# A change to a kernel

A Trainium2 kernel in raw Bass. Each change is traced through the code before it is run; then its result is given, and at the end why.

## The inputs

The reference program's inputs, by name, type and shape:

~~~text
x: float32 [8, 512, 256]
cond_1024: float32 [8, 256]
mask_BxS_bk1: bool [8, 512]
L0_cond_Wq: float32 [256, 256]
L0_cond_bq: float32 [256]
L0_cond_Wk: float32 [256, 256]
L0_cond_bk: float32 [256]
L0_cond_Wv: float32 [256, 256]
L0_cond_bv: float32 [256]
L0_cond_Wo: float32 [256, 256]
L0_cond_bo: float32 [256]
L0_cond_Wln1: float32 [256, 512]
L0_cond_bln1: float32 [512]
L0_cond_Wln2: float32 [256, 512]
L0_cond_bln2: float32 [512]
L0_cond_W1: float32 [256, 1024]
L0_cond_b1: float32 [1024]
L0_cond_W2: float32 [1024, 256]
L0_cond_b2: float32 [256]
L1_cond_W_mod: float32 [256, 1536]
L1_cond_b_mod: float32 [1536]
L1_cond_W_qkv: float32 [256, 3072]
L1_cond_W_out: float32 [1024, 256]
L1_cond_b_out: float32 [256]
L1_cond_W1: float32 [256, 1024]
L1_cond_b1: float32 [1024]
L1_cond_W2: float32 [1024, 256]
L1_cond_b2: float32 [256]
L2_cond_qkv_w: float32 [768, 256]
L2_cond_qkv_b: float32 [768]
L2_cond_proj_w: float32 [256, 256]
L2_cond_proj_b: float32 [256]
L2_cond_fc1_w: float32 [1024, 256]
L2_cond_fc1_b: float32 [1024]
L2_cond_fc2_w: float32 [256, 1024]
L2_cond_fc2_b: float32 [256]
L2_cond_ada_w: float32 [1536, 256]
L2_cond_ada_b: float32 [1536]
L3_cond_norm1_w: float32 [256]
L3_cond_norm1_b: float32 [256]
L3_cond_norm2_w: float32 [256]
L3_cond_norm2_b: float32 [256]
L3_cond_adaln1_W: float32 [256, 768]
L3_cond_adaln1_b: float32 [768]
L3_cond_adaln2_W: float32 [256, 768]
L3_cond_adaln2_b: float32 [768]
L3_cond_in_proj_W: float32 [256, 1024]
L3_cond_conv_w: float32 [512, 1, 4]
L3_cond_conv_b: float32 [512]
L3_cond_x_proj_W: float32 [512, 80]
L3_cond_dt_proj_W: float32 [16, 512]
L3_cond_dt_proj_b: float32 [512]
L3_cond_A_log: float32 [512, 32]
L3_cond_Dp: float32 [512]
L3_cond_out_proj_W: float32 [512, 256]
L3_cond_w1: float32 [256, 384]
L3_cond_w2: float32 [256, 384]
L3_cond_w3: float32 [384, 256]
~~~

## The kernel

This version passes the check below. Parts that the changes do not touch are left out, as marked.

~~~python
import concourse.bass as bass
from concourse import mybir
import math
from contextlib import ExitStack
from dataclasses import dataclass
FP32 = mybir.dt.float32
FP32R = mybir.dt.float32r
BF16 = mybir.dt.bfloat16
U8 = mybir.dt.uint8
ALU = mybir.AluOpType
ACT = mybir.ActivationFunctionType
AX = mybir.AxisListType
P = 128
B, T, D = 8, 512, 256
TT = T // P
DC = D // P
# ... lines 17 to 22 left out
Q_PART = (0, 0, 1, 1, 0, 2)
K_PART = (0, 1, 0, 1, 2, 0)
HD = 16
# ... lines 26 to 32 left out
NJ = 2
HB = P // NJ
DTL = NS
TAPS = 4
HID = (int(2 / 3 * 2 * D) + 63) // 64 * 64
HC = HID // P
# ... lines 39 to 54 stand in the diff
        self.nc, self.tag = nc, tag
        self.region = {name: n for n, (_, _, names) in enumerate(regions) for name in names.split()}
        self.next = [start for start, _, _ in regions]
        self.end = [end for _, end, _ in regions]
    def __call__(self, name, shape, dt):
        size = (math.prod(shape[1:]) * (2 if dt == BF16 else 4) + 31) // 32 * 32
        n = self.region[name]
# ... lines 62 to 64 left out
        return self.nc.alloc_sbuf_tensor_at(f"{self.tag}_{name}", shape, dt, offset=offset)
def nothing(*_):
    return None
@dataclass
class First:
# ... lines 70 to 72 left out
    rstd: object
    stats: object
    scaled: object
    xn: object
# ... lines 77 to 101 left out
    def transpose(self, nc, pe, ident, c, to):
        if c == 0:
            pe.wait_ge(*self.S.at("xn", TT))
        for t in range(TT):
            last = nc.tensor.transpose(to[:, t * P:(t + 1) * P], self.xn[:, t, c * P:(c + 1) * P], ident[:, :])
        last.then_inc(self.S["hT_filled"], 1)
    def modulate(self, nc, act, c, of):
        if c == 0:
            act.wait_ge(*self.S.at("cur_ahead", 1))
        act.wait_ge(*self.S.at("hT_filled", c + 1))
        nc.scalar.activation(self.hT[:, c, :], of, ACT.Identity, bias=self.cur[:, self.shift + c:self.shift + c + 1],
# ... lines 113 to 119 left out
LN_SEMS = ["cur_ahead", "stats", "aggr", "var_eps", "rstd", "xn", "hT_filled", "hT"]
class Norm:
    def __init__(self, sb, S, ident, half, eps):
        self.S, self.ident, self.half, self.eps = S, ident, half, eps
        self.st = sb("ln_stats", [P, 2, TT, 6], FP32)
        self.mv = sb("ln_mean_var", [P, 2, TT, 2], FP32)
        self.ve = sb("ln_var_eps", [P, 2, TT], FP32)
        self.rs = sb("ln_rstd", [P, 2, TT], FP32)
        self.xn = sb("ln_xn", [P, TT, D], FP32)
    def vector(self, nc, dve, x, n):
        self.stats(nc, dve, x, n)
        self.scaled(nc, dve, x, n)
    def stats(self, nc, dve, x, n):
        S = self.S
        for t in range(TT):
            nc.vector.bn_stats(self.st[:, n, t, :], x[:, t, :]).then_inc(S["stats"], 1)
        dve.wait_ge(*S.at("stats", TT * (n + 1)))
        for t in range(TT):
            nc.vector.bn_aggr(self.mv[:, n, t, :], self.st[:, n, t, :]).then_inc(S["aggr"], 1)
    def scaled(self, nc, dve, x, n):
        S = self.S
        dve.wait_ge(*S.at("rstd", n + 1))
        if n or S.batch:
            dve.wait_ge(*S.at("hT_filled", DC * n))
        for t in range(TT):
            nc.vector.tensor_scalar(self.xn[:, t, :], x[:, t, :], self.mv[:, n, t, 0:1], self.rs[:, n, t:t + 1],
                                    ALU.subtract, ALU.mult).then_inc(S["xn"], 1)
    def gpsimd(self, nc, pool, n):
        S = self.S
        pool.wait_ge(*S.at("aggr", TT * (n + 1)))
        nc.gpsimd.tensor_scalar(self.ve[:, n, :], self.mv[:, n, :, 1], self.eps, None, ALU.add)\
            .then_inc(S["var_eps"], 1)
        pool.wait_ge(*S.at("var_eps", n + 1))
        nc.gpsimd.tensor_tensor(self.rs[:, n, :], self.ve[:, n, :], self.half[:, :], ALU.pow).then_inc(S["rstd"], 1)
    def tensor(self, nc, pe, n, banks):
        S = self.S
        pe.wait_ge(*S.at("xn", TT * (n + 1)))
        for c in range(DC):
            for t in range(TT):
                last = nc.tensor.transpose(banks[c][:, t * P:(t + 1) * P], self.xn[:, t, c * P:(c + 1) * P],
                                           self.ident[:, :])
            last.then_inc(S["hT_filled"], 1)
    def scalar(self, nc, act, n, banks, hT, cur, scale, shift):
        S = self.S
        for c in range(DC):
            act.wait_ge(*S.at("hT_filled", DC * n + c + 1))
            nc.scalar.activation(hT[:, c, :], banks[c], ACT.Identity, bias=cur[:, shift + c:shift + c + 1],
                                 scale=cur[:, scale + c:scale + c + 1]).then_inc(S["hT"], 1)
class NormAhead:
    def __init__(self, norm, consts, sb, hT, mod0, n_mod, scale, shift):
        self.norm, self.x, self.mod, self.hT = norm, consts["x"], consts["mod"], hT
        self.mod0, self.n_mod, self.scale, self.shift = mod0, n_mod, scale, shift
        self.cur = sb("cur_ahead", [P, n_mod], FP32)
    def of(self, b):
        return self.x[:, bass.ds(b, 1), :, :].rearrange("p b t d -> p (b t) d")
    def vector(self, nc, dve, b, n):
        self.stats(nc, dve, b, n)
        self.scaled(nc, dve, b, n)
    def scaled(self, nc, dve, b, n):
        self.norm.scaled(nc, dve, self.of(b), n)
    def take_columns(self, nc, dve, b):
        nc.vector.tensor_copy(self.cur[:, :], self.mod[:, bass.ds(b, 1), self.mod0:self.mod0 + self.n_mod]
                              .rearrange("p b m -> p (b m)")).then_inc(self.norm.S["cur_ahead"], 1)
    def stats(self, nc, dve, b, n):
        self.take_columns(nc, dve, b)
        self.norm.stats(nc, dve, self.of(b), n)
    def scalar(self, nc, act, n, banks):
        act.wait_ge(self.norm.S["cur_ahead"], 1)
        self.norm.scalar(nc, act, n, banks, self.hT, self.cur, self.scale, self.shift)
    def first(self, nc, banks):
        with nc.Block() as block:
            @block.gpsimd
            def _(pool):
                self.norm.gpsimd(nc, pool, 0)
            @block.vector
            def _(dve):
                self.vector(nc, dve, 0, 0)
            @block.scalar
            def _(act):
                self.scalar(nc, act, 0, banks)
            @block.tensor
            def _(pe):
                self.norm.tensor(nc, pe, 0, banks)
        nc.all_engine_barrier(sems_to_clear=self.norm.S.range)
class Gates:
    def __init__(self, nc, tag, sb, S, mod, columns):
        self.S, self.mod, self.columns = S, mod, columns
        self.rows = sb("gate_rows", [P, len(columns), D], FP32)
        self.dram = nc.dram_tensor(f"{tag}_gates_dram", (B, len(columns), D), FP32, kind="Internal").ap()
# ... lines 209 to 236 left out
def mlp_tensor(nc, pe, S, banks, hT, w1, w2, g, norm, ahead=None):
# ... lines 238 to 264 left out
class Modulation:
    FIRST, REST = range(0, MOD1), range(MOD1, MODS)
    def __init__(self, nc, consts, io, sb, banks):
        self.nc, self.io, self.c = nc, io, consts
        self.mod, self.ident, self.ones = consts["mod"], consts["ident"], consts["ones"]
        self.w = sb("mod_w", [P, DC, MODS * P], FP32)
        self.bias = sb("mod_bias", [P, MODS], FP32)
        self.nw, self.nb = sb("mod_norm_w", [P, 2 * DC], FP32), sb("mod_norm_b", [P, 2 * DC], FP32)
        self.cT, self.scT = sb("mod_cT", [P, DC, B], FP32), sb("mod_silu_cT", [P, DC, B], FP32)
        self.m8, self.v32 = sb("mask_u8", [B, T], U8), sb("mask_f32", [B, T], FP32)
        self.v16, self.bar = sb("mask_bf16", [B, T], BF16), sb("mask_bar", [B, T], BF16)
        self.ones16 = sb("ones_bf16", [1, T], BF16)
        self.acc = [bank[:, 0:MODS * B].rearrange("p (m b) -> p m b", b=B) for bank in banks]
        sem = nc.alloc_semaphore
        self.s_in, self.s_w, self.s_x = sem("mod_in"), [sem(f"mod_w{n}") for n in range(2)], [sem(f"x{n}") for n in range(3)]
        self.s_silu, self.s_filled, self.s_steps = sem("mod_silu"), [sem(f"mod_filled{n}") for n in range(2)], sem("mod_steps")
        self.s_consts, self.s_mask_in, self.s_mask, self.s_mask_out = (sem(n) for n in (
            "consts", "mask_in", "mask_steps", "mask_out"))
        self.done = 0
# ... lines 284 to 287 left out
    def load_x(self, sp, n):
        batches = (slice(0, 1), slice(1, 2), slice(2, B))[n]
# ... lines 290 to 320 left out
    def fill(self, pe, m):
        n = m >= MOD1
        part = (self.FIRST, self.REST)[n]
        if m == part.start:
# ... lines 325 to 331 left out
        if m == part.stop - 1:
# ... lines 333 to 336 left out
    def columns(self, dve, n, scales):
        nc, mod = self.nc, self.mod
        part = slice((self.FIRST, self.REST)[n].start, (self.FIRST, self.REST)[n].stop)
        dve.wait_ge(self.s_filled[n], 1)
        self.step(nc.vector.tensor_tensor(mod[:, :, part].rearrange("p b m -> p m b"), self.acc[n][:, part, :],
                                          self.bias[:, part].unsqueeze(2).broadcast_to([P, part.stop - part.start, B]),
# ... lines 343 to 369 left out
def narrow_attention_layer(nc, consts, io, tag, mod0, eps, masked, pool_of, regions):
    ident, ones, mod = consts["ident"], consts["ones"], consts["mod"]
    x = consts["x"]
# ... lines 373 to 384 left out
    SLOTS = 3 * GH
    CH = H // DC
    GATES_AT = TILES + 6
    SUMS_AT = LEAD + (NG - 1) * GT + 8
    SPREADS_AT = (SUMS_AT + 4, SUMS_AT + 6, SUMS_AT + 8)
    AHEAD_AT_UP = 7
    QK_BANKS, V_BANKS, UP_BANKS, EARLY_MAX_BANK = (7, 6, 0, 1), (2, 3), (4, 5, 2, 3), 4
# ... lines 392 to 398 stand in the diff
    if True:
        sb = Arena(nc, tag, regions)
        wq, wk, wv = (sb(f"w{n}", [P, DC, D], FP32) for n in "qkv")
        wo = sb("wo", [P, NG, D], FP32)
        w1 = sb("w1", [P, DC, MLP], FP32)
        w2 = sb("w2", [P, MC, D], FP32)
        bqk = sb("bqk", [P, 2 * DC], FP32)
# ... lines 406 to 422 left out
        scratch = nc.dram_tensor(f"{tag}_parts_dram", (DC, 2, P, SPLIT, T), BF16, kind="Internal").ap()
        psum = consts["psum"]
        bank = [psum[:, n, :] for n in range(8)]
        RING0 = 4
        LATE_RING = (6, 0, 1)
# ... lines 428 to 434 left out
        S = Semaphores(pool_of, LN_SEMS + [
# ... lines 436 to 438 left out
            "exp", "av", "oT", "sum_filled", "rec", "rec_rep", "head_filled", "oT_norm", "y_filled", "res", "up_filled", "gelu",
            "down_filled", "mlp_out", "mlp_res"], {
            "cur_ahead": 1, "stats": 2 * TT, "aggr": 2 * TT, "var_eps": 2, "rstd": 2, "xn": 2 * TT, "hT_filled": 2 * DC,
            "hT": 2 * DC, "cur": 1, "gate_rows": 16, "qk_filled": 2 * DC,
            "v_filled": 2, "qk": 2 * DC, "part1": 2 * DC, "rest": 2 * DC, "part2": 2 * DC, "part3": 2 * DC, "v": 2,
            "parts_out0": 16, "parts_out1": 16, "parts_out2": 16, "parts_out3": 16, "stacks0": 16 * 2 * len(Q_PART),
            "stacks1": 16 * 2 * len(Q_PART), "valid_in": 16, "mask_in": 32, "max_filled": TILES, "max_taken": TILES,
# ... lines 446 to 452 stand in the diff
        gates = Gates(nc, tag, sb, S, mod, [mod0 + gate1, mod0 + gate2]) if gated else None
        LOADS, LATE = 6, 5 + GH
        def load(sp):
            for to, of in ((wq, "wq"), (wk, "wk"), (wv, "wv")):
                sp.dma_start(to[:, :, :], io[tag + of].rearrange("(c p) n -> p c n", p=P)).then_inc(S["load"], 16)
            sp.dma_start(bqk[:, 0:DC], io[tag + "bq"]).then_inc(S["load"], 16)
            sp.dma_start(bqk[:, DC:2 * DC], io[tag + "bk"]).then_inc(S["load"], 16)
            sp.dma_start(bv[:, :], io[tag + "bv"].unsqueeze(0).broadcast_to([P, D])).then_inc(S["load"], 16)
        def late_sync(sp):
            for to, of in ((w1, "w1"), (w2, "w2")):
                sp.dma_start(to[:, :, :], io[tag + of].rearrange("(c p) n -> p c n", p=P)).then_inc(S["late"], 16)
            for to, of in ((bo, "bo"), (b2, "b2")):
                sp.dma_start(to[:, :], io[tag + of].unsqueeze(0).broadcast_to([P, D])).then_inc(S["late"], 16)
# ... lines 466 to 480 left out
        def stack_in(sp, c, which):
            stack, part = ((qs, Q_PART), (ks, K_PART))[which]
            sp.wait_ge(*S.at(f"parts_out{2 * c + which}", 16))
            for s, p_ in enumerate(part):
                of = scratch[c, which, :, p_, :].rearrange("(h d) t -> d h t", d=HD)
                sp.dma_start(stack[s * HD:(s + 1) * HD, c * CH:(c + 1) * CH, :], of).then_inc(S[f"stacks{c}"], 16)
# ... lines 487 to 558 left out
        def make_max_rows(dve, of, done):
# ... lines 560 to 562 left out
            nc.vector.tensor_scalar(mrow[:, 0, :], of[0:GH, :], -1.0, None, ALU.mult).then_inc(S["max_part1"], 1)
            dve.wait_ge(*S.at("max_part1", done))
            nc.vector.scalar_tensor_tensor(mrow[:, 1, :], of[0:GH, :], -1.0, mrow[:, 0, :],
# ... lines 566 to 651 left out
        def second_scalar(act):
            act.wait_ge(*S.at("cur_ahead", 2))
            ahead.scalar(nc, act, 1, bank[0:DC])
        first = First(
            S=S, load=load, sync=first_sync, rstd=lambda pool: norm.gpsimd(nc, pool, 0),
            stats=lambda dve: ahead.stats(nc, dve, 0, 0), scaled=lambda dve: ahead.scaled(nc, dve, 0, 0),
            xn=norm.xn, hT=hT, cur=ahead.cur, scale=scale1, shift=shift1,
# ... lines 659 to 665 left out
        def alone(setup):
            with nc.Block() as block:
                @block.sync
                def _(sp):
                    setup.load_first(sp)
                    load(sp)
                    setup.load_rest(sp)
                    setup.masks_out(sp)
                    first_sync(sp)
                @block.gpsimd
                def _(pool):
                    setup.constants(pool)
                    norm.gpsimd(nc, pool, 0)
                    first_gpsimd(pool)
                    second_gpsimd(pool)
                @block.vector
                def _(dve):
                    dve.wait_ge(setup.s_x[0], 16)
                    norm.stats(nc, dve, ahead.of(0), 0)
                    setup.mask_rows(dve)
                    setup.first_columns(dve)
                    ahead.take_columns(nc, dve, 0)
                    ahead.scaled(nc, dve, 0, 0)
                    first_vector_stats(dve)
                    first_vector_scaled(dve)
                    dve.wait_ge(setup.s_x[1], 16)
                    second_vector(dve)
                    first_vector_down(dve)
                    setup.rest_columns(dve)
                    dve.wait_ge(setup.s_x[2], 16)
                @block.scalar
                def _(act):
                    setup.silu(act)
                    ahead.scalar(nc, act, 0, bank[0:DC])
                    first_scalar_heads(act)
                    first_scalar_norm(act)
                    first_scalar_gelu(act)
                    second_scalar(act)
                @block.tensor
                def _(pe):
                    for m in setup.FIRST:
                        setup.fill(pe, m)
                    pe.wait_ge(setup.s_consts, 4)
                    norm.tensor(nc, pe, 0, bank[0:DC])
                    first_tensor_project(pe)
                    first_tensor_norm(pe)
                    rest = iter(setup.REST)
                    for n in range(len(setup.REST) - LEAD // 3):
                        setup.fill(pe, next(rest))
                        if n == SECOND_AT:
                            second_tensor(pe)
                    first_tensor_down(pe)
                    for n in range(LEAD):
                        first_tensor_step(pe, n)
                        if n % 3 == 2:
                            setup.fill(pe, next(rest))
                    first_tensor_end(pe)
            nc.all_engine_barrier(sems_to_clear=S.range)
        def about(b):
            return b + 1 < B, b + 2 < B, x[:, b, :, :]
        def mlp_residual(pool, x_b):
            over = lambda row: row.unsqueeze(1).broadcast_to([P, 2, D])
            for k in range(2):
                done = RES_STEPS * k - 2 * RES_STEPS
                half, x_half = tmp[:, k, :, :], x_b[:, 2 * k:2 * k + 2, :]
                pool.wait_ge(*S.at("mlp_out", k - 1))
                nc.gpsimd.tensor_tensor(half, half, over(b2[:, :]), ALU.add).then_inc(S["mlp_res"], 1)
                pool.wait_ge(*S.at("mlp_res", done + 1))
                if gated:
                    nc.gpsimd.tensor_tensor(half, half, over(gates.rows[:, 1, :]), ALU.mult).then_inc(S["mlp_res"], 1)
                    pool.wait_ge(*S.at("mlp_res", done + 2))
                nc.gpsimd.tensor_tensor(x_half, x_half, half, ALU.add).then_inc(S["mlp_res"], 1)
        def sync_batch(sp, b, F):
            more, more2, x_b = about(b)
            if b == 0:
                late_sync(sp)
            if F:
                F.load(sp)
            if more:
                valid_sync(sp, b + 1)
            for gg in range(1, NG):
                max_rows_in(sp, gg, gg)
                if gated and gg == 1:
                    if S.batch:
                        sp.wait_ge(*S.at("mlp_res", 0))
                    gates.rows_in(sp, b)
            if more:
                qkv_sync(sp, b + 1)
                max_rows_in(sp, 0, NG)
            if F:
                sp.wait_ge(*S.at("oT", NG))
                F.sync(sp)
        def gpsimd_batch(pool, b, F):
            more, more2, x_b = about(b)
            if b == 0:
                late_gpsimd(pool)
            if S.batch:
                mlp_residual(pool, x[:, b - 1, :, :])
            if F:
                F.gpsimd_begin(pool)
                F.rstd(pool)
                pool.wait_ge(*S.at("oT", NG))
                F.gpsimd_heads(pool)
            norm.gpsimd(nc, pool, 0)
            if more2:
                norm.gpsimd(nc, pool, 1)
            if F:
                F.gpsimd(pool)
                F.gpsimd_second(pool)
        def vector_batch(dve, b, F):
# ... lines 776 to 790 left out
            for n in range(LEAD, TILES + GT):
# ... lines 792 to 797 left out
                if F and n == STATS_AT:
                    F.stats(dve)
# ... lines 800 to 813 left out
            if S.batch:
                dve.wait_ge(*S.at("mlp_res", 0))
            residual(nc, dve, S, [psum[:, 2:4, 0:D], psum[:, 4:6, 0:D]], bo[:, :],
                     gates.rows[:, 0, :] if gated else None, tmp, x_b, 0, "y_filled")
            norm.stats(nc, dve, x_b, 0)
# ... lines 819 to 837 left out
                    take_v(dve, k)
                part3(dve, 2)
                part3(dve, 3)
            if more2:
                ahead.vector(nc, dve, b + 2, 1)
            if more:
                for n in range(LEAD):
# ... lines 845 to 851 stand in the diff
                F.vector_end(dve)
        def scalar_batch(act, b, F):
            more, more2, x_b = about(b)
            def head_out(gg):
                act.wait_ge(*S.at("av", TT * (gg + 1)))
                nc.scalar.activation(oT[:, gg, :], bank[7], ACT.Copy).then_inc(S["oT"], 1)
            for n in range(0, TILES, 2):
# ... lines 859 to 882 left out
            for j in range(MC):
# ... lines 884 to 886 left out
                if j == 1 and F:
                    F.scalar_gelu(act)
                act.wait_ge(*S.at("up_filled", j + 1))
                nc.scalar.activation(g[:, j, :], bank[UP_BANKS[j % 4]],
                                     ACT.Gelu_apprx_tanh if masked else ACT.Gelu,
                                     bias=b1[:, j:j + 1]).then_inc(S["gelu"], 1)
                if j + 1 == MC and more2:
# ... lines 894 to 900 stand in the diff
                                         ACT.Copy).then_inc(S["mlp_out"], 1)
            if F:
                F.scalar_end(act)
        def tensor_batch(pe, b, F):
            more, more2, x_b = about(b)
            def slot_free(pe, slot):
                of = slot - len(LATE_RING)
                rows = sum(rows_slot(gg) < of for gg in range(1, NG))
                if rows + 1 < NG and rows_slot(rows + 1) == of:
                    pe.wait_ge(*S.at("max_part2", rows + 1))
                elif of >= 0 or S.batch:
                    pe.wait_ge(*S.at("max_taken", of - rows + 1))
            def late_scores(n):
                if n == LEAD and S.batch:
                    pe.wait_ge(*S.at("mlp_out", -1))
# ... lines 916 to 931 left out
            def values(q):
# ... lines 933 to 935 left out
                if q == 0 and S.batch:
                    pe.wait_ge(*S.at("mlp_out", 0))
# ... lines 938 to 1046 left out
                                pe.wait_ge(*S.at("hT", 2 * DC))
                        early_scores(pe, early, LATER)
                        if early == FIRST_ROWS_AT:
                            pe.wait_ge(*S.at("max_taken", LATER + GT))
                            max_transposes(pe, 0, bank[EARLY_MAX_BANK])
                        early += 1
            if F:
# ... lines 1054 to 1089 stand in the diff
    shift1, scale1, gate1, shift2, scale2, gate2 = (k * DC for k in range(6))
    n_mod = 6 * DC
    PAIRS = H // 2
    UNITS = PAIRS * TT
    LEAD = 2
    EARLY = UNITS - LEAD
    RING = 4
# ... lines 1097 to 1103 left out
    JOINED = B - 1
    RES_STEPS = 3
    if True:
# ... lines 1107 to 1122 left out
        psum = consts["psum"]
        bank = [psum[:, n, :] for n in range(8)]
        S = Semaphores(pool_of, LN_SEMS + [
# ... lines 1126 to 1128 left out
            "cur_ahead": 1, "stats": 2 * TT, "aggr": 2 * TT, "var_eps": 2, "rstd": 2, "xn": 2 * TT, "hT_filled": 2 * DC,
# ... lines 1130 to 1132 left out
            "res": 2 * 2 * RES_STEPS, "up_filled": MC, "gelu": MC, "down_filled": 2})
        norm = Norm(sb, S, ident, consts["half"], eps)
        hT, hT_mlp = sb("hT", [P, DC, T], FP32), sb("hT_mlp", [P, DC, T], FP32)
        ahead = NormAhead(norm, consts, sb, hT, mod0, n_mod, scale1, shift1)
# ... lines 1137 to 1140 left out
        def load(sp):
            for to, of in ((wq, "wq"), (wk, "wk"), (wv, "wv")):
                sp.dma_start(to[:, :, :], io[tag + of].rearrange("(c p) n -> p c n", p=P)).then_inc(S["load"], 16)
        def late_sync(sp):
            for to, of in ((wo, "wo"), (w1, "w1"), (w2, "w2")):
                sp.dma_start(to[:, :, :], io[tag + of].rearrange("(c p) n -> p c n", p=P)).then_inc(S["late"], 16)
            for to, of in ((bo, "bo"), (b2, "b2")):
                sp.dma_start(to[:, :], io[tag + of].unsqueeze(0).broadcast_to([P, D])).then_inc(S["late"], 16)
# ... lines 1149 to 1163 left out
        def projected(pair, which, of):
            if which == 0:
                nc.scalar.activation(qT[:, pair % RING, :], of, ACT.Copy, scale=float(HD1) ** -0.5)\
                    .then_inc(S["proj"], 1)
            elif which == 1:
                nc.scalar.activation(kT[:, pair % RING, :], of, ACT.Copy).then_inc(S["proj"], 1)
            else:
                half = slice(pair % 2 * 2, pair % 2 * 2 + 2)
                nc.scalar.activation(v[:, pair // 2 % 2, half, :].rearrange("p t n -> p (t n)"), of, ACT.Copy)\
# ... lines 1173 to 1225 left out
        first = First(
            S=S, load=load, sync=nothing, rstd=lambda pool: norm.gpsimd(nc, pool, 0),
            stats=lambda dve: ahead.stats(nc, dve, 0, 0), scaled=lambda dve: ahead.scaled(nc, dve, 0, 0),
            xn=norm.xn, hT=hT, cur=ahead.cur, scale=scale1, shift=shift1, gpsimd=first_gpsimd,
# ... lines 1230 to 1233 left out
        def about(b):
            more = b + 1 < B
            return more, 1 if more else 0, x[:, b, :, :]
        def sync_batch(sp, b, F):
            more, n_mlp, x_b = about(b)
            if b == 0:
                late_sync(sp)
                gates.columns_out(sp)
            if S.batch:
                sp.wait_ge(*S.at("res", 0))
            gates.rows_in(sp, b)
            if F:
                sp.wait_ge(*S.at("proj", IN_LOOP))
                F.load(sp)
                sp.wait_ge(*S.at("oT", PAIRS))
                F.sync(sp)
        def gpsimd_batch(pool, b, F):
            more, n_mlp, x_b = about(b)
            for i in range(EARLY):
                if i == SCALED_AT - 1 and more:
                    norm.gpsimd(nc, pool, 0)
                if i == NEXT_SCALED_AT - 1 and F:
                    F.rstd(pool)
                pool.wait_ge(*S.at("rec", i + 1))
                normalise(i + LEAD)
            norm.gpsimd(nc, pool, n_mlp)
            if more:
                for i in range(EARLY, UNITS):
                    pool.wait_ge(*S.at("rec", i + 1))
                    normalise(i - EARLY)
            if F:
                pool.wait_ge(*S.at("oT", PAIRS))
                pool.wait_ge(*S.at("rstd", n_mlp + 1))
                F.gpsimd(pool)
                F.gpsimd_second(pool)
        def vector_batch(dve, b, F):
# ... lines 1270 to 1278 left out
            for u in range(UNITS):
# ... lines 1280 to 1290 left out
                if u == STATS_AT and more:
                    ahead.stats(nc, dve, b + 1, 0)
                if u == SCALED_AT and more:
                    ahead.scaled(nc, dve, b + 1, 0)
                if u == NEXT_STATS_AT and F:
                    dve.wait_ge(*S.at("proj", IN_LOOP))
                    F.stats(dve)
# ... lines 1298 to 1302 left out
            norm.stats(nc, dve, x_b, n_mlp)
# ... lines 1304 to 1316 left out
        def scalar_batch(act, b, F):
# ... lines 1318 to 1327 left out
            for u in range(UNITS):
# ... lines 1329 to 1341 left out
                if u in AHEAD_AT_UNIT and more:
                    c = AHEAD_AT_UNIT.index(u)
                    act.wait_ge(*S.at("cur_ahead", 1))
                    act.wait_ge(*S.at("hT_filled", c + 1))
# ... lines 1346 to 1374 left out
        def tensor_batch(pe, b, F):
# ... lines 1376 to 1411 left out
            def project_ahead(u):
# ... lines 1413 to 1415 left out
                elif S.batch:
                    pe.wait_ge(*S.at("res", 1 - RES_STEPS))
                project(pair_of(m), m % 3, bank[PROJ_BANK])
            def rows_ahead(u):
# ... lines 1420 to 1426 left out
                if u in AHEAD_AT_UNIT and more:
                    c = AHEAD_AT_UNIT.index(u)
                    if c == 0:
                        pe.wait_ge(*S.at("proj", IN_LOOP))
                        pe.wait_ge(*S.at("xn", TT))
                    else:
                        pe.wait_ge(*S.at("hT", c))
                    for tt in range(TT):
                        last = nc.tensor.transpose(bank[PROJ_BANK][:, tt * P:(tt + 1) * P],
                                                   norm.xn[:, tt, c * P:(c + 1) * P], ident[:, :])
                    last.then_inc(S["hT_filled"], 1)
# ... lines 1438 to 1520 left out
        def body(following):
            for part in (range(JOINED), range(JOINED, B)):
                F = following if part.stop == B else None
                with nc.Block() as block:
                    @block.sync
                    def _(sp):
                        for b in part:
                            S.batch = b - part.start
                            sync_batch(sp, b, F)
                    @block.gpsimd
                    def _(pool):
                        for b in part:
                            S.batch = b - part.start
                            gpsimd_batch(pool, b, F)
                    @block.vector
                    def _(dve):
                        for b in part:
                            S.batch = b - part.start
                            vector_batch(dve, b, F)
                    @block.scalar
                    def _(act):
                        for b in part:
                            S.batch = b - part.start
                            scalar_batch(act, b, F)
                    @block.tensor
                    def _(pe):
                        for b in part:
                            S.batch = b - part.start
                            tensor_batch(pe, b, F)
                S.batch = 0
                nc.all_engine_barrier(sems_to_clear=consts["all_sems"] if F else S.range)
        return first, body
def mamba_layer(nc, consts, io, tag, mod0, eps, store, store_half, pool_of, regions):
    ident, ones, mod, x = consts["ident"], consts["ones"], consts["mod"], consts["x"]
# ... lines 1555 to 1562 left out
    RES_STEPS = 2
# ... lines 1564 to 1582 left out
    if True:
# ... lines 1584 to 1602 left out
        S = Semaphores(pool_of, LN_SEMS + [
# ... lines 1604 to 1608 left out
            "cur_ahead": 1, "stats": 2 * TT, "aggr": 2 * TT, "var_eps": 2, "rstd": 2, "xn": 2 * TT, "hT_filled": 2 * DC,
# ... lines 1610 to 1615 left out
            "res": 2 * RES_STEPS + 2, "mlp_add": 2, "up_filled": HC, "silu": HC, "prod": HC, "down_filled": 2})
# ... lines 1617 to 1619 left out
        psum = consts["psum"]
# ... lines 1621 to 1629 left out
        norm = Norm(sb, S, ident, consts["half"], eps)
        hT = sb("hT", [P, DC, T], FP32)
        ahead = NormAhead(norm, consts, sb, hT, mod0, n_mod, scale1, shift1)
# ... lines 1633 to 1662 left out
        def late_sync(sp):
            for to, of in ((wout, "wout"), (w1, "w1"), (w2, "w2"), (w3, "w3")):
                sp.dma_start(to[:, :, :], io[tag + of].rearrange("(c p) n -> p c n", p=P)).then_inc(S["late"], 16)
# ... lines 1666 to 1674 left out
        def scale_pair(q):
            k, c = q // IC, q % IC
            w, g, _ = split(k * IC)
# ... lines 1678 to 1682 left out
        def scale_last(k, ops):
            w, g, _ = split(k * IC)
# ... lines 1685 to 1722 left out
        def tail_gpsimd(pool):
            for k in range(2):
                pool.wait_ge(*S.at("aggr", 2 * (k + 1)))
                nc.gpsimd.tensor_scalar(norm.ve[:, 0, rows(k)], norm.mv[:, 0, rows(k), 1], eps, None, ALU.add)\
                    .then_inc(S["var_eps"], 1)
                pool.wait_ge(*S.at("var_eps", k + 1))
                nc.gpsimd.tensor_tensor(norm.rs[:, 0, rows(k)], norm.ve[:, 0, rows(k)], consts["half"][:, rows(k)],
                                        ALU.pow).then_inc(S["rstd"], 1)
        def tail_vector(dve, x_end):
            dve.wait_ge(*S.at("gate_rows", 16))
            for k in range(2):
# ... lines 1734 to 1737 left out
                dve.wait_ge(*S.at("res", RES_STEPS * k + 1))
                nc.vector.tensor_tensor(x_end[:, rows(k), :], x_end[:, rows(k), :], tmp[:, k, :, :],
                                        ALU.add).then_inc(S["res"], 1)
                dve.wait_ge(*S.at("res", RES_STEPS * (k + 1)))
                for t in (2 * k, 2 * k + 1):
                    nc.vector.bn_stats(norm.st[:, 0, t, :], x_end[:, t, :]).then_inc(S["stats"], 1)
                dve.wait_ge(*S.at("stats", 2 * (k + 1)))
                for t in (2 * k, 2 * k + 1):
                    nc.vector.bn_aggr(norm.mv[:, 0, t, :], norm.st[:, 0, t, :]).then_inc(S["aggr"], 1)
                dve.wait_ge(*S.at("rstd", k + 1))
                dve.wait_ge(*S.at("hT_filled", 0))
                for t in (2 * k, 2 * k + 1):
                    nc.vector.tensor_scalar(norm.xn[:, t, :], x_end[:, t, :], norm.mv[:, 0, t, 0:1],
                                            norm.rs[:, 0, t:t + 1], ALU.subtract, ALU.mult).then_inc(S["xn"], 1)
# ... lines 1752 to 1757 left out
        def tail_scalar(act):
# ... lines 1759 to 1761 left out
            def take_rows(k):
                for c in range(DC):
                    act.wait_ge(*S.at("hT_filled", DC * k + c + 1))
# ... lines 1765 to 1778 left out
        def tail_tensor(pe):
            def transpose_rows(k):
                pe.wait_ge(*S.at("xn", 2 * (k + 1)))
                for c in range(DC):
                    for t in (2 * k, 2 * k + 1):
                        last = nc.tensor.transpose(bank[c][:, t * P:(t + 1) * P], norm.xn[:, t, c * P:(c + 1) * P],
                                                   ident[:, :])
                    last.then_inc(S["hT_filled"], 1)
            def up_half(k, j):
# ... lines 1788 to 1791 left out
                elif j == 2:
                    pe.wait_ge(*S.at("res", RES_STEPS + 1))
# ... lines 1794 to 1842 left out
        def between_vector(dve, x_end, nxt, gate):
            end, begin = x_end is not None, nxt < B
# ... lines 1845 to 1857 left out
            if end:
# ... lines 1859 to 1861 left out
                norm.stats(nc, dve, x_end, 1 if begin else 0)
# ... lines 1863 to 1890 left out
        def between_scalar(act, end, begin, nxt):
            if begin and end:
                act.wait_ge(*S.at("cur_ahead", 1))
# ... lines 1894 to 2102 left out
        first = First(
            S=S, load=load, sync=first_sync, rstd=lambda pool: norm.gpsimd(nc, pool, 0),
            stats=lambda dve: ahead.stats(nc, dve, 0, 0), scaled=lambda dve: ahead.scaled(nc, dve, 0, 0),
            xn=norm.xn, hT=hT, cur=ahead.cur, scale=scale1, shift=shift1,
# ... lines 2107 to 2112 left out
        def sync_batch(sp, b):
            begin, x_of_b = about(b)
            if S.batch:
                sp.wait_ge(*S.at("dtxT_filled", 0))
            for k in range(UNITS // IC):
                if k == STORE_AT and b:
                    sp.wait_ge(*S.at("mlp_add", 0))
                    store(sp, b - 1)
                if k == (STORE_AT if b else ROWS_FIRST_AT):
                    gates.rows_in(sp, b)
                w, g, _ = split(k * IC)
                if k >= CS:
                    sp.wait_ge(*S.at("hc", IC * (k - CS + 1)))
                for j in range(NJ):
                    sp.dma_start(c_rep[half(j), k % CS, :],
                                 c_dram[w, NJ * g + j, :].unsqueeze(0).broadcast_to([HB, T]))\
                        .then_inc(S["c_rep"], 16)
                if k == CS - 1 and b == 0:
                    late_sync(sp)
                    gates.columns_out(sp)
                sp.wait_ge(*S.at("c_rep", 16 * NJ * (k + 1)))
            if begin:
                between_sync(sp)
            else:
                for k in range(2):
                    sp.wait_ge(*S.at("res", 2 * RES_STEPS + RES_STEPS * (k + 1)))
                    store_half(sp, b, k)
        def gpsimd_batch(pool, b):
            begin, x_of_b = about(b)
            for i in range(UNITS - 1):
# ... lines 2143 to 2167 left out
                if i == STATS_AFTER and begin:
                    pool.wait_ge(*S.at("aggr", TT))
                    nc.gpsimd.tensor_scalar(mid_ve[:, :], mid_mv[:, :, 1], eps, None, ALU.add).then_inc(S["var_eps"], 1)
                    pool.wait_ge(*S.at("var_eps", 1))
                    nc.gpsimd.tensor_tensor(mid_rs[:, :], mid_ve[:, :], consts["half"][:, :],
                                            ALU.pow).then_inc(S["rstd"], 1)
                if i == BIAS_AFTER and begin:
                    pool.wait_ge(*S.at("rstd", 1))
# ... lines 2176 to 2182 left out
                if i == COLUMNS_AFTER and begin:
                    nc.gpsimd.tensor_copy(ahead.cur[:, :], mod[:, b + 1, mod0:mod0 + n_mod])\
                        .then_inc(S["cur_ahead"], 1)
            between_gpsimd(pool, True, begin)
        def vector_batch(dve, b):
# ... lines 2188 to 2203 left out
            for i in range(UNITS):
# ... lines 2205 to 2213 left out
                if i == STATS_AFTER and begin:
                    for t in range(TT):
                        nc.vector.bn_stats(mid_st[:, t, :], x[:, b + 1, t, :]).then_inc(S["stats"], 1)
                    dve.wait_ge(*S.at("stats", TT))
                    for t in range(TT):
                        nc.vector.bn_aggr(mid_mv[:, t, :], mid_st[:, t, :]).then_inc(S["aggr"], 1)
# ... lines 2220 to 2226 left out
        def scalar_batch(act, b):
            begin, x_of_b = about(b)
            def scales(q):
                k, c = q // IC, q % IC
                if c == 0 and k >= 2:
                    act.wait_ge(*S.at("bx_filled", IC * (k - 1) - FILLED))
                if k == 1 and c == 2 and S.batch:
                    act.wait_ge(*S.at("down_filled", 0))
                scale_pair(q)
            def decays(i):
                if i >= DECAYS:
                    act.wait_ge(*S.at("scan", i - DECAYS + 1))
                if i < IC:
                    act.wait_ge(s_dt_rep[i], dt_rep_of(b))
                decay_unit(i)
            for q in range(IC, PAIRS_AHEAD):
                scales(q)
            for i in range(UNITS):
                if i + DECAYED < UNITS:
                    decays(i + DECAYED)
                if i + PAIRS_AHEAD < UNITS:
                    scales(i + PAIRS_AHEAD)
                if i == SCALED_AFTER and begin:
                    act.wait_ge(*S.at("norm_bias", 2))
                    act.wait_ge(*S.at("bx_filled", UNITS - IC - FILLED))
                    for t in range(TT):
                        nc.scalar.activation(norm.xn[:, t, :], x[:, b + 1, t, :], ACT.Identity,
                                             bias=mid_bias[:, t:t + 1], scale=mid_rs[:, t:t + 1]).then_inc(S["xn"], 1)
            between_scalar(act, True, begin, b + 1)
# ... lines 2256 to 2305 left out
        def body():
            with nc.Block() as block:
                @block.sync
                def _(sp):
                    for b in range(B):
                        S.batch = b
                        sync_batch(sp, b)
                @block.gpsimd
                def _(pool):
                    for b in range(B):
                        S.batch = b
                        gpsimd_batch(pool, b)
                @block.vector
                def _(dve):
                    for b in range(B):
                        S.batch = b
                        vector_batch(dve, b)
                @block.scalar
                def _(act):
                    for b in range(B):
                        S.batch = b
                        scalar_batch(act, b)
                @block.tensor
                def _(pe):
                    for b in range(B):
                        S.batch = b
                        tensor_batch(pe, b)
            S.batch = 0
            nc.all_engine_barrier(sems_to_clear=S.range)
# ... lines 2335 to 2421 left out
def program(nc, io, out):
    for name, dt, rows in (("valid", FP32, B), ("valid16", BF16, B), ("bar16", BF16, B), ("ones16", BF16, 1)):
        io[name] = nc.dram_tensor(f"{name}_dram", (rows, T), dt, kind="Internal").ap()
    with ExitStack() as ctx:
        sb = lambda n, s, d: ctx.enter_context(nc.sbuf_tensor(n, s, d))
        consts = {"x": sb("x_sb", [P, B, TT, D], FP32), "ident": sb("ident", [P, P], FP32),
                  "ones": sb("ones", [P, P], FP32), "mod": sb("mod", [P, B, MODS], FP32),
                  "half": sb("minus_half", [P, TT], FP32)}
        pools = [[ctx.enter_context(nc.semaphore(f"body{k}_{n}")) for n in range(BODY_SEMS)] for k in range(2)]
        consts["all_sems"] = range(pools[0][0].num, pools[1][-1].num + 1)
        consts["psum"] = ctx.enter_context(nc.psum_tensor("psum", [P, 8, T], FP32))
# ... lines 2433 to 2436 left out
        def store(sp, b):
            sp.dma_start(out[b].rearrange("(t p) d -> p t d", p=P), consts["x"][:, b, :, :]).then_inc(s_out, 16)
        def store_half(sp, b, k):
            sp.dma_start(out[b].rearrange("(t p) d -> p t d", p=P)[:, 2 * k:2 * k + 2, :],
                         consts["x"][:, b, 2 * k:2 * k + 2, :]).then_inc(s_out, 16)
# ... lines 2442 to 2448 left out
        with nc.Block() as block:
            @block.sync
            def _(sp):
                sp.wait_ge(s_out, 16 * (B + 1))
def kernel(**inputs):
# ... lines 2454 to 2459 left out
    for name, lay in _INPUTS.items():
        a = np.ascontiguousarray(lay(given))
        arrays[f"in_{name}"] = a
        io[name] = nc.dram_tensor(f"in_{name}", a.shape, mybir.dt.from_np(a.dtype), kind="ExternalInput").ap()
# ... lines 2464 to 2467 left out
~~~

## The check

Each version is built for the chip and then run in the instruction-level simulator with its race detector on. The run must end, and the outputs must be finite and agree with the reference within bounds. A version can fail by a data race, a semaphore race, a deadlock, NaN or inf, wrong values, a read of memory that it has not written, or a refusal by the build. The simulator fills memory that was never written with NaN and refuses most reads of bytes that still belong to an earlier tile.

## Change 1, to the kernel above

~~~diff
--- before.py
+++ after.py
@@ -39,16 +39,18 @@
 MOD0, MOD1, MOD2, MOD3 = 0, 4 * DC, 10 * DC, 16 * DC
 MODS = 22 * DC
 class Semaphores:
-    def __init__(self, pool, names, each=()):
+    def __init__(self, pool, names, each=(), lacking=()):
         assert len(set(names)) == len(names) <= len(pool)
         self.range = range(pool[0].num, pool[0].num + len(pool))
         assert [s.num for s in pool] == list(self.range)
         self.of = dict(zip(names, pool))
         self.each, self.batch = dict(each), 0
+        self.lacking = dict(lacking)
     def __getitem__(self, name):
         return self.of[name]
     def at(self, name, n):
-        return self.of[name], self.batch * self.each.get(name, 0) + n
+        lacking = self.lacking.get(name, 0) if self.batch == B - 1 else 0
+        return self.of[name], self.batch * self.each.get(name, 0) - lacking + n
 BASE, END = 51744, 229344
 class Arena:
     def __init__(self, nc, tag, regions):
@@ -392,7 +394,6 @@
     RES_STEPS = 3 if gated else 2
     STATS_AT, SCALED_AT, FILLED_AT = LEAD + 10, LEAD + 14, TILES + 2
     SECOND_AT = 13
-    JOINED = B - 1
     CUR_AT = LEAD + 6
     FIRST_ROWS_AT = GT + 1
     FIRST_QK_BANKS, FIRST_V_BANKS = (7, 6, 0, 1), (7, 6)
@@ -446,7 +447,8 @@
             "maxT_filled": NG, "max_part1": NG, "max_part2": NG, "max_rows": 32 * NG, "st_filled": TILES // 2,
             "exp": TILES // 2, "av": TT * NG, "oT": NG, "sum_filled": NG, "rec": NG, "rec_rep": 2, "head_filled": NG,
             "oT_norm": NG, "y_filled": 2, "res": 2 * RES_STEPS, "up_filled": MC, "gelu": MC, "down_filled": 2,
-            "mlp_out": 2, "mlp_res": 2 * RES_STEPS})
+            "mlp_out": 2, "mlp_res": 2 * RES_STEPS},
+            {"cur_ahead": 1, "stats": TT, "aggr": TT, "var_eps": 1, "rstd": 1, "xn": TT, "hT_filled": DC, "hT": DC})
         norm = Norm(sb, S, ident, consts["half"], eps)
         hT, hT_mlp = sb("hT", [P, DC, T], FP32), sb("hT_mlp", [P, DC, T], FP32)
         ahead = NormAhead(norm, consts, sb, hT, mod0, n_mod, scale1, shift1)
@@ -845,7 +847,7 @@
                     take_max(dve, n, LATER + n + 1)
                     if n == FIRST_ROWS_AT:
                         make_max_rows(dve, bank[EARLY_MAX_BANK], NG)
-            if b + 1 >= JOINED:
+            if not more:
                 residual(nc, dve, S, bank[6:8], b2[:, :], gates.rows[:, 1, :] if gated else None, tmp, x_b, 1,
                          "down_filled")
             if F:
@@ -894,7 +896,7 @@
                     ahead.scalar(nc, act, 1, bank[0:DC])
                 if j + 1 == AHEAD_AT_UP and F:
                     F.scalar_up(act)
-            if b + 1 < JOINED:
+            if more:
                 for k in range(2):
                     act.wait_ge(*S.at("down_filled", k + 1))
                     nc.scalar.activation(tmp[:, k, :, :].rearrange("p t n -> p (t n)"), bank[6 + k],
@@ -1054,36 +1056,35 @@
                 pe.wait_ge(*S.at("res", 2 * 2 * RES_STEPS))
                 F.tensor_end(pe)
         def body(following):
-            for part in (range(JOINED), range(JOINED, B)):
-                F = following if part.stop == B else None
-                with nc.Block() as block:
-                    @block.sync
-                    def _(sp):
-                        for b in part:
-                            S.batch = b - part.start
-                            sync_batch(sp, b, F)
-                    @block.gpsimd
-                    def _(pool):
-                        for b in part:
-                            S.batch = b - part.start
-                            gpsimd_batch(pool, b, F)
-                    @block.vector
-                    def _(dve):
-                        for b in part:
-                            S.batch = b - part.start
-                            vector_batch(dve, b, F)
-                    @block.scalar
-                    def _(act):
-                        for b in part:
-                            S.batch = b - part.start
-                            scalar_batch(act, b, F)
-                    @block.tensor
-                    def _(pe):
-                        for b in part:
-                            S.batch = b - part.start
-                            tensor_batch(pe, b, F)
-                S.batch = 0
-                nc.all_engine_barrier(sems_to_clear=consts["all_sems"] if F else S.range)
+            F_of = lambda b: following if b == B - 1 else None
+            with nc.Block() as block:
+                @block.sync
+                def _(sp):
+                    for b in range(B):
+                        S.batch = b
+                        sync_batch(sp, b, F_of(b))
+                @block.gpsimd
+                def _(pool):
+                    for b in range(B):
+                        S.batch = b
+                        gpsimd_batch(pool, b, F_of(b))
+                @block.vector
+                def _(dve):
+                    for b in range(B):
+                        S.batch = b
+                        vector_batch(dve, b, F_of(b))
+                @block.scalar
+                def _(act):
+                    for b in range(B):
+                        S.batch = b
+                        scalar_batch(act, b, F_of(b))
+                @block.tensor
+                def _(pe):
+                    for b in range(B):
+                        S.batch = b
+                        tensor_batch(pe, b, F_of(b))
+            S.batch = 0
+            nc.all_engine_barrier(sems_to_clear=consts["all_sems"])
         return first, alone, body
 def wide_attention_layer(nc, consts, io, tag, mod0, eps, pool_of, regions):
     ident, ones, mod, x = consts["ident"], consts["ones"], consts["mod"], consts["x"]
~~~

### Trace

1. Hunks in order.
   - `Semaphores.__init__` gains `lacking`. `at` subtracts `lacking[name]` when `batch == B - 1`.
   - The narrow layer loses `JOINED`.
   - The narrow `Semaphores` call passes lacking counts for cur_ahead, stats, aggr, var_eps, rstd, xn, hT_filled and hT.
   - `vector_batch`: the DVE MLP residual (banks 6,7, `tmp`, `gates.rows[:, 1]`) moves from `b + 1 >= JOINED` (b = 6, 7) to `not more` (b = 7).
   - `scalar_batch`: the copies of banks 6,7 into `tmp` with `mlp_out` move from b <= 5 to b <= 6.
   - `body`: one block over b = 0..7 with `S.batch = b`, `F` only for b = 7, and one barrier that clears `all_sems`.

2. Class change. The call order is `(pool, names, each, lacking)`, and the dict is the fourth argument. `B` is a module constant (8). The wide and mamba layers pass none, so `dict(())` gives 0 for every name. A following layer's `first` closures use that layer's own `S`, whose batch is 0, so nothing is subtracted there either.

3. Are the lacking counts right? In batch b, pass n=0 (MLP norm of x_b) always runs. Pass n=1 runs under `if more2`, with `b + 2 < B`.
   - stats: batches 0..5 give 8 each (48), batch 6 gives TT = 4, total 52. Base in batch 7 is 7*8 - 4 = 52. Equal.
   - aggr and xn have the same numbers.
   - var_eps, rstd: 6*2 + 1 = 13; base 14 - 1 = 13.
   - hT_filled, hT: 6*4 + 2 = 26; base 28 - 2 = 26.
   - cur_ahead: 6 in batches 0..5, 0 in batch 6; base 7 - 1 = 6.

   All eight agree.

4. Waits on those in batch 7. `Norm.stats` waits 52 + 4 = 56 after its own four increments. The pool waits aggr 56, then var_eps 14. `scaled` waits rstd 14, then, since `S.batch` is true, hT_filled 26, which is exactly what batch 6 left, so xn is not overwritten before its last transposes. PE waits xn 56, and ACT waits hT_filled 27 and 28. Each is reachable, and none is met by an earlier increment.

5. Does batch 6 wait for an n=1 that never runs? `lacking` applies only in batch 7, so batch 6 keeps its old thresholds, and it already ran as S.batch = 6 in the old first part. Nothing changes there apart from the residual branch and the copies of banks 6,7 with `mlp_out`.

6. Other counts. Do `max_taken`, `exp`, `av`, `qk`, `v`, `stacks`, `parts_out` and `valid_in` fall short in batch 6? The printed work for the next batch (`valid_sync`, `qkv_sync`, `max_rows_in(sp, 0, NG)`, the early takes) hangs on `more`, true at b = 6. Batch 6 therefore leaves to batch 7 what batch 5 leaves to batch 6. Many lines are left out, but these bodies do not change.

7. `mlp_out`. Batches 0..6 now give 2 each, 14 in all. In batch 7, `mlp_residual(pool, x[:, 6])` waits `14 + k - 1`: 13 for k=0, 14 for k=1. Before the change batch 6 gave none, and batch 7 had S.batch = 0, so both sides moved together. PE's late wait `S.at("mlp_out", -1)` is 13 and `S.at("mlp_out", 0)` is 14, which guard banks 6 and 7. Reachable.

8. `mlp_res`, gated, RES_STEPS 3. Batches 1..6 give 6 each (36), and the base for batch 7 is 42. k=0: done = -6; waits 37, 38. k=1: done = -3; waits 40, 41. Final total 42. DVE waits `S.at("mlp_res", 0)` = 42 before the attention residual uses `tmp`. SP waits 42 before `gates.rows_in(sp, 7)`. So are `tmp` and rows[1] still held for b=6 when batch 7 rewrites them? The two waits at 42 close that. Ungated, with 2 steps, the total is 7*4 = 28 and also matches.

9. `res`. The attention residual gives 2*RES_STEPS per batch. Batch 6 no longer adds the DVE MLP residual to it, so the base 7*2*RES_STEPS holds. Had batch 6 kept that branch, batch 7 would start too high. In batch 7 the second residual adds 2*RES_STEPS, and PE's `S.at("res", 2 * 2 * RES_STEPS)` asks for base + 4*RES_STEPS, which is the final sum.

10. Removed barrier: what did it order between b = 6 and b = 7? Apart from steady-state hazards guarded by the `if S.batch` waits, now active, there is F's work. `F.load(sp)` is issued at the start of batch 7 on SP with no wait in front of it in that batch, and the Trainium skill page on DMA says the ordering a kernel author has is the completion semaphore. Could it overwrite this layer's wq, wk, wv, bqk or bv, dead in batch 7, while batch 6 still reads them?
    - SP in batch 6 ends with `qkv_sync(sp, 7)`. Its `stack_in` waits `parts_out`, which follow the q and k projections.
    - Then comes `max_rows_in(sp, 0, NG)`. Its wait is left out, but its source is written by `make_max_rows`, in DVE's early loop.
    - DVE issues that after `take_v` and `part3` of the same batch, and `take_v` needs the v projection from PE.

    So readers of these weights and of hT precede `F.load` through semaphores. Buffers still live in batch 7 (w1, w2, wo) had to be spared before as well. The region table is left out, so placement cannot be checked further.

11. F on the other engines. `F.stats` reads x[:, 0], whose MLP residual was added by the pool in batch 1; DVE has since waited `mlp_res` in every later batch. `F.gpsimd_begin` now follows `mlp_residual` for b=6 on the pool; its body is left out. `F.rstd` waits on the next layer's semaphores, from the other pool. x[:, 1] was finished in batch 2.

12. PSUM at the joint. The down products of b=6 in banks 6,7 are read by ACT in batch 6 and guarded by `mlp_out` (step 7). The y banks 2..5 are reused as between earlier batches. In batch 7 DVE reads banks 6,7 after `down_filled` 15 and 16; ACT no longer reads them, and `F.tensor_end` follows the full `res` wait. No two engines are left unordered in what is printed.

13. Final barrier. It now always clears `all_sems`, where the old first part cleared `S.range`. It stands after the whole block, with S.batch back at 0, and F's increments were cleared the same way before. F may be None; the wider clear then only resets idle semaphores. No printed narrow line still names `JOINED`, and the wide layer defines its own.

14. Weighing. All thresholds computed by hand agree with the increments, and the two moved conditions fit the `mlp_residual` call in batch 7. The riskiest new access is `F.load` (with the other F work) running without a barrier after batch 6; the line that closes it is `max_rows_in(sp, 0, NG)` behind `make_max_rows`, itself behind `take_v`. What remains is hidden region overlap. The forecast is a pass.

Verdict before the run: it passes the check (chance of passing: 77 in 100).

### Result

The version passed the check.

## Why change 1 passed

A near version deadlocked:

~~~text
DeadlockException: Deadlock detected!
simulate(): machine quiescent with 63 timeline(s) still parked — deadlock:
  core 0 I-1208: parked on SemWait { wait: SyncWait { sync_type: semaphore, id: 102, ant_name: Some("body0_2"), wait_mode: sem_ge_imm, wait_value: Some(60), wait_reg: None }, receive_overhead_ns: 35 }
  core 0 I-3044: parked on SemWait { wait: SyncWait { sync_type: semaphore, id: 101, ant_name: Some("body0_1"), wait_mode: sem_ge_imm, wait_value: Some(60), wait_reg: None }, receive_overhead_ns: 7 }
[cut]
~~~

From that version to this one:

~~~diff
--- before.py
+++ after.py
@@ -40,5 +40,5 @@
 MODS = 22 * DC
 class Semaphores:
-    def __init__(self, pool, names, each=()):
+    def __init__(self, pool, names, each=(), lacking=()):
         assert len(set(names)) == len(names) <= len(pool)
         self.range = range(pool[0].num, pool[0].num + len(pool))
@@ -46,8 +46,10 @@
         self.of = dict(zip(names, pool))
         self.each, self.batch = dict(each), 0
+        self.lacking = dict(lacking)
     def __getitem__(self, name):
         return self.of[name]
     def at(self, name, n):
-        return self.of[name], self.batch * self.each.get(name, 0) + n
+        lacking = self.lacking.get(name, 0) if self.batch == B - 1 else 0
+        return self.of[name], self.batch * self.each.get(name, 0) - lacking + n
 BASE, END = 51744, 229344
 class Arena:
@@ -446,5 +448,6 @@
             "exp": TILES // 2, "av": TT * NG, "oT": NG, "sum_filled": NG, "rec": NG, "rec_rep": 2, "head_filled": NG,
             "oT_norm": NG, "y_filled": 2, "res": 2 * RES_STEPS, "up_filled": MC, "gelu": MC, "down_filled": 2,
-            "mlp_out": 2, "mlp_res": 2 * RES_STEPS})
+            "mlp_out": 2, "mlp_res": 2 * RES_STEPS},
+            {"cur_ahead": 1, "stats": TT, "aggr": TT, "var_eps": 1, "rstd": 1, "xn": TT, "hT_filled": DC, "hT": DC})
         norm = Norm(sb, S, ident, consts["half"], eps)
         hT, hT_mlp = sb("hT", [P, DC, T], FP32), sb("hT_mlp", [P, DC, T], FP32)
~~~

The change runs batches 0 to 7 in one block, so `at` multiplies `each` by 7 in the last batch. That product is too large for the layer-norm semaphores. The pass with n = 1 stands under `more2`, `b + 2 < B`, so batch 6 skips it.

For `stats`, batches 0 to 5 give 8 increments each and batch 6 gives 4, 52 in all. The plain base would be 7 * 8 = 56. Batch 7 adds four more and reaches 56, while `dve.wait_ge(*S.at("stats", TT * (n + 1)))` would ask for 60.

The near version lacks only the `lacking` count. Its message shows `body0_1` and `body0_2` waited on at 60. `LN_SEMS` puts `stats` at index 1 and `aggr` at index 2, so these are the DVE wait in `Norm.stats` and the Pool wait in `Norm.gpsimd`. The first can never be met, nor can the second: `aggr` too would reach only 56, and `bn_aggr` comes after the first wait.

`- lacking + n` with `"stats": TT, "aggr": TT` makes both waits 56. The kernel before the change split the batches at `JOINED`, so batch 7 ran with `S.batch = 0` after a clear, and its base was 0.

The deciding rule comes from the code: a threshold must not exceed the increments that really run. The message confirms it.

The trace in hindsight. The forecast was right. Step 3 decided it: bases 52 for `stats`, `aggr` and `xn`, 13 for `var_eps` and `rstd`, 26 for `hT_filled` and `hT`, and 6 for `cur_ahead`, each equal to the increments before batch 7. Steps 4, 7, 8 and 9 recount correctly, among them `mlp_res` at 37, 38, 40 and 41.

Step 10 rested on left-out lines for the wait in `max_rows_in` and for `take_v`, and step 6 took the unprinted counters by analogy. Step 11 left the body of `F.gpsimd_begin` open. The pass settles these doubts for the simulator, region overlap under `F.load` included; a chip was not run.

To carry over. When split batches are joined so that a threshold becomes batch number times a fixed count, add up the increments of every earlier batch, above all one that skips a conditional pass such as `more2`, and compare the sum with the new base.
